# A change to a kernel

A Trainium2 kernel in raw Bass. Each change is traced through the code before it is run; then its result is given, and at the end why.

## The inputs

From the reference program:

~~~python
kernel_name = 'mk_flamingo_gated_d2_seqx_r8_975eb1'
~~~

The reference program's inputs, by name, type and shape:

~~~text
x: float32 [8, 128, 128]
ctx_1024: float32 [8, 128, 128]
g_xattn: float32 [2]
g_ffn: float32 [2]
L0_xattn_w_q: float32 [128, 128]
L0_xattn_b_q: float32 [128]
L0_xattn_w_k: float32 [128, 128]
L0_xattn_b_k: float32 [128]
L0_xattn_w_v: float32 [128, 128]
L0_xattn_b_v: float32 [128]
L0_xattn_w_o: float32 [128, 128]
L0_xattn_b_o: float32 [128]
L0_ffn_w_gate: float32 [512, 128]
L0_ffn_w_up: float32 [512, 128]
L0_ffn_w_down: float32 [128, 512]
L1_xattn_Wq: float32 [128, 128]
L1_xattn_bq: float32 [128]
L1_xattn_Wk: float32 [128, 128]
L1_xattn_bk: float32 [128]
L1_xattn_Wv: float32 [128, 128]
L1_xattn_bv: float32 [128]
L1_xattn_Wo: float32 [128, 128]
L1_xattn_bo: float32 [128]
L1_ffn_Wg: float32 [16, 128]
L1_ffn_We_gate: float32 [16, 64, 128]
L1_ffn_We_up: float32 [16, 64, 128]
L1_ffn_We_down: float32 [16, 128, 64]
L1_ffn_Ws_gate: float32 [256, 128]
L1_ffn_Ws_up: float32 [256, 128]
L1_ffn_Ws_down: float32 [128, 256]
L1_ffn_Wsg: float32 [1, 128]
~~~

## The kernel

This version passes the check below. Parts that the changes do not touch are left out, as marked.

~~~python
from contextlib import ExitStack
import numpy as np
import concourse.bass as bass
from concourse import mybir
F32 = mybir.dt.float32
BF16 = mybir.dt.bfloat16
ALU = mybir.AluOpType
ACT = mybir.ActivationFunctionType
AX = mybir.AxisListType
B, S, D = 8, 128, 128
H, DK = 16, 8
NG, NJ = 8, 2
Q_PART = (0, 0, 1, 0, 2, 1, 1, 2)
K_PART = (0, 1, 0, 2, 0, 1, 2, 1)
NB = 4
VH = 8 * 128
DIAG = 128 + DK
INNER = 512
KEYS = 8
HALF = 4
NE, HID, SHARED = 16, 64, 256
NR = NE + 1
NC = (NE * HID + SHARED) // 128
SCALE = float(DK) ** -0.5
EPS = 1e-5
QMIN = 1e-5
MAGIC = 1.5 * 2.0 ** 23
MASKED = -1e30
A_WQ, A_WK, A_WV, A_WO, A_ID, A_BO, A_BV = (128 * k for k in range(7))
A_BQ, A_BK, A_GX, A_GF = 896, 897, 898, 900
A_COLS = 902
L_WQ, L_WK, L_WV, L_WO, L_MK, L_MV = (128 * k for k in range(6))
L_BQ, L_BK, L_BV = 768, 769, 770
L_COLS = 771
def build(nc, x, ctxT, aw, rows, fw, lw, sel, ew, out):
    es = ExitStack()
    with es:
        def sb(name, shape, dt=F32):
            return es.enter_context(nc.sbuf_tensor(name, shape, dt))
        def sem(name):
            return es.enter_context(nc.semaphore(name))
        bank = [es.enter_context(nc.psum_tensor(f"bank{i}", [128, 512], F32)) for i in range(8)]
        x_all = sb("x_all", [128, B * D])
# ... lines 44 to 49 left out
        identb = sb("identb", [128, 128], BF16)
# ... lines 51 to 55 left out
        stats = sb("stats", [128, B * 6])
        mv = sb("mv", [128, B * 2])
        ve = sb("ve", [128, B])
        mhalf = sb("mhalf", [128, B])
        rstd = sb("rstd", [128, B])
        ident = a[:, A_ID:A_ID + 128]
        values = sb("values", [128, B * D])
        vm = sb("vm", [128, VH + VH + 128])
        W = HALF * 128
# ... lines 65 to 81 left out
        fclip = sb("fclip", [128, 3])
# ... lines 83 to 87 left out
        f_xn = kxf[:, 0:B * D]
        f_t = kxf[:, B * D:2 * B * D]
        f_xq = sb("f_xq", [128, B * D], BF16)
        f_a = sb("f_a", [128, 3, B])
        f_deq = sb("f_deq", [128, 2, B])
        f_xqT = sb("f_xqT", [128, B * S], BF16)
# ... lines 94 to 134 left out
            n4r t4p t4s lgp lgs r_top r_two r_rest r_chosen r_le r_ex r_exc r_den r_rden r_wt r_split wTp wTs
            e_Gp e_gp e_up e_silr e_tr e_hr e_yp e_res""".split()
        sm = {n: sem(n) for n in names}
        block = es.enter_context(nc.Block())
        def diagonal(u, half):
            at = u * VH + 64 * half
            return vm[:, at:at + 8 * DIAG].rearrange("p (h e) -> p h e", e=DIAG)[:, :, 0:DK]
        def tok(t, n, w=128):
            return t[:, bass.ts(n, w)]
        STEPS2 = 4
        @block.sync
        def _(sp):
            sp.dma_start(x_all[:, :], x).then_inc(sm["ld_x"], 16)
            sp.dma_start(a[:, :], aw).then_inc(sm["ld_a"], 16)
            sp.dma_start(fws[:, :], fw).then_inc(sm["ld_f"], 16)
            for s in range(2):
                sp.wait_ge(sm["p_lo"], 2 * s + 1)
                sp.wait_ge(sm["kx_zero1" if s else "kx_zero"], 1)
                for r in range(8):
                    for j in range(NJ):
                        sp.dma_start(kx[16 * r + 8 * j:16 * r + 8 * j + 8, :, j, s * W:(s + 1) * W],
                                     parts[64 * j:64 * j + 64, 2 * s, K_PART[r], :]).then_inc(sm[f"packed_k{s}"], 16)
            sp.dma_start(ews[:, :], ew).then_inc(sm["ld_e"], 16)
            for s in range(2):
                sp.wait_ge(sm["e_res"], s + 1)
                sp.dma_start(out[:, s * W:(s + 1) * W], x_all[:, s * W:(s + 1) * W]).then_inc(sm["stored"], 16)
            sp.wait_ge(sm["stored"], 32)
        @block.gpsimd
        def _(pool):
            nc.gpsimd.memset(identb[:, :], 0.0).then_inc(sm["ident_ok"], 1)
            nc.gpsimd.memset(maskb[:, :], 0.0).then_inc(sm["ident_ok"], 1)
            pool.wait_ge(sm["ident_ok"], 2)
            nc.gpsimd.affine_select(out=identb[:, :], in_=identb[:, :], compare_op=ALU.not_equal, fill=1.0,
                                    base=0, pattern=[[-1, 128]], channel_multiplier=1).then_inc(sm["ident_ok"], 1)
            nc.gpsimd.affine_select(out=maskb[:, :], in_=maskb[:, :], compare_op=ALU.is_ge, fill=MASKED,
                                    base=0, pattern=[[-1, 128]], channel_multiplier=1).then_inc(sm["ident_ok"], 1)
            nc.gpsimd.memset(ones_row[:, :], 1.0).then_inc(sm["const_ok"], 1)
            nc.gpsimd.memset(ones_sq[:, :], 1.0).then_inc(sm["const_ok"], 1)
            nc.gpsimd.memset(mhalf[:, :], -0.5).then_inc(sm["const_ok"], 1)
            nc.gpsimd.memset(top2[:, :, :], 3e38).then_inc(sm["const_ok"], 1)
            pool.wait_ge(sm["const_ok"], 4)
            def rstd_of(r):
                pool.wait_ge(sm["ln_mv"], 8 * (r + 1))
                nc.gpsimd.tensor_scalar(ve[:, :], mv[:, :].rearrange("p (b t) -> p b t", t=2)[:, :, 1], EPS, None,
                                        ALU.add).then_inc(sm["ln_ve"], 1)
                pool.wait_ge(sm["ln_ve"], r + 1)
                nc.gpsimd.tensor_tensor(rstd[:, :], ve[:, :], mhalf[:, :], ALU.pow).then_inc(sm["ln_rstd"], 1)
            nc.gpsimd.memset(vm[:, :], 0.0).then_inc(sm["vm_zero"], 1)
            rstd_of(0)
            pool.wait_ge(sm["vm_zero"], 1)
            for u in range(2):
                nc.gpsimd.memset(diagonal(u, 1 - u), 1.0).then_inc(sm["vm_ok"], 1)
            def pack_queries(s):
                pool.wait_ge(sm["p_lo"], 2 * s + 2)
                for r in range(8):
                    pool.dma_start(qx[16 * r:16 * r + 16, :, s * W:(s + 1) * W],
                                   parts[:, 2 * s + 1, Q_PART[r], :]).then_inc(sm[f"packed_q{s}"], 16)
            nc.gpsimd.memset(kx[:, :, :, W:2 * W].bitcast(F32), 0.0).then_inc(sm["kx_zero1"], 1)
            pool.wait_ge(sm["gbo_ok"], 1)
            pool.wait_ge(sm["a_xn"], 2)
            nc.gpsimd.tensor_tensor(x_all[:, :].rearrange("p (b d) -> p b d", d=D),
                                    x_all[:, :].rearrange("p (b d) -> p b d", d=D),
                                    gbo[:, :].unsqueeze(1).to_broadcast([128, B, D]), ALU.add).then_inc(sm["x_bo"], 1)
            pack_queries(0)
            pack_queries(1)
            pool.wait_ge(sm["w_scale"], 1)
            for m in range(3):
                nc.gpsimd.tensor_scalar(fq32[:, bass.ts(m, INNER)], fws[:, bass.ts(m, INNER)], fscale[:, m:m + 1],
                                        MAGIC, ALU.mult, ALU.add).then_inc(sm["w_r32"], 1)
            for m in range(3):
                pool.wait_ge(sm["w_r32"], m + 1)
                nc.gpsimd.tensor_scalar(fq32[:, bass.ts(m, INNER)], fq32[:, bass.ts(m, INNER)], MAGIC, 1.0,
                                        ALU.subtract, ALU.min).then_inc(sm["w_clipd"], 1)
            for m in range(3):
                pool.wait_ge(sm["w_clipd"], m + 1)
                nc.gpsimd.tensor_scalar(fq[:, m, :], fq32[:, bass.ts(m, INNER)], -1.0, None,
                                        ALU.max).then_inc(sm["w_q"], 1)
            rstd_of(1)
            rstd_of(2)
            rstd_of(3)
        @block.scalar
        def _(act):
            act.dma_start(cT[:, 0:W], ctxT[:, 0:W]).then_inc(sm["ld_c"], 16)
            act.dma_start(cT[:, W:2 * W], ctxT[:, W:2 * W]).then_inc(sm["ld_c"], 16)
            act.dma_start(bo[:, :], rows).then_inc(sm["ld_r"], 16)
            act.dma_start(lws[:, :], lw).then_inc(sm["ld_l"], 16)
            act.dma_start(sels[:, :], sel).then_inc(sm["ld_s"], 16)
            act.wait_ge(sm["ld_a"], 16)
            nc.scalar.activation(tg[:, :], a[:, A_GX:A_GX + 4], ACT.Tanh).then_inc(sm["gates_ok"], 1)
            act.wait_ge(sm["gates_ok"], 1)
            nc.scalar.activation(gbo[:, :], a[:, A_BO:A_BO + D], ACT.Copy, scale=tg[:, 0:1]).then_inc(sm["gbo_ok"], 1)
            def project_copy(m):
                bias = a[:, A_BQ:A_BQ + 1] if m % 2 else a[:, A_BK:A_BK + 1]
                act.wait_ge(sm["p_proj"], m + 1)
                nc.scalar.activation(parts[:, m, 0, :], bank[m][:, :], ACT.Identity, bias=bias).then_inc(sm["p_hi"], 1)
                nc.scalar.activation(full[:, m, :], bank[m][:, :], ACT.Identity, bias=bias).then_inc(sm["p_full"], 1)
            def xT_copy(s):
                act.wait_ge(sm["a_xT"], s + 1)
                nc.scalar.activation(xnT[:, s, :], bank[6 + s][:, :], ACT.Copy).then_inc(sm["a_xTs"], 1)
            project_copy(0)
            xT_copy(0)
# ... lines 236 to 239 left out
            def sums_copy(n, u):
                act.wait_ge(sm["a_PV"], 4 * n + 2 * u + 2)
                nc.scalar.activation(lsum[64 * u:64 * u + 64, :], bank[6 + u][64 - 64 * u:128 - 64 * u, 0:S],
                                     ACT.Copy).then_inc(sm["a_ls"], 1)
            def exp(n, j, first=False):
                act.wait_ge(sm["a_sub"], 4 * n + j + 1)
                if not first:
                    act.wait_ge(sm["a_T"], 4 * n + j - 3)
                nc.scalar.activation(pr[:, j, :], sx[:, j, :], ACT.Exp, scale=SCALE).then_inc(sm["a_exp"], 1)
            def masked_values(n, u, first=False):
                if not first:
                    act.wait_ge(sm["a_PV"], 4 * n - 2 + 2 * u)
                nc.scalar.activation(diagonal(u, u), values[:, bass.ds(n * D + 64 * u, 64)]
                                     .rearrange("p (h e) -> p h e", e=DK), ACT.Copy).then_inc(sm["a_vm"], 1)
            def attn(n, first, last):
                def pT_copy(j):
                    act.wait_ge(sm["a_T"], 4 * n + j + 1)
                    if not first or j >= 2:
                        act.wait_ge(sm["a_PV"], 4 * n + j - 1)
                    nc.scalar.activation(pT[:, j % 2, :], bank[4 + j % 2][:, :], ACT.Copy).then_inc(sm["a_Ts"], 1)
                pT_copy(0)
                exp(n, 3, first)
                pT_copy(1)
                masked_values(n, 1, first)
                if not last:
                    exp(n + 1, 0)
                pT_copy(2)
                if not last:
                    exp(n + 1, 1)
                pT_copy(3)
                sums_copy(n, 0)
                if not last:
                    masked_values(n + 1, 0)
                    exp(n + 1, 2)
                sums_copy(n, 1)
            for j in range(3):
                exp(0, j, True)
            act.wait_ge(sm["v_ok"], 2)
            act.wait_ge(sm["vm_ok"], 2)
            masked_values(0, 0, True)
            attn(0, True, False)
            with act.Fori(1, B - 1) as n:
                attn(n, False, False)
            attn(B - 1, False, True)
            act.wait_ge(sm["f_xqTp"], 1)
            nc.scalar.activation(f_xqT[:, :], bank[0][:, :].bitcast(BF16), ACT.Copy).then_inc(sm["f_xqTs"], 1)
            act.wait_ge(sm["f_deqr"], 2)
            def silu(n, u):
                act.wait_ge(sm["f_gp"], n + 1)
                nc.scalar.activation(f_sil[:, u, :], bank[1 + u][:, :], ACT.Silu,
                                     scale=f_deq[:, 0, bass.ds(n, 1)]).then_inc(sm["f_silr"], 1)
            def hidden_scale(n, u):
                act.wait_ge(sm["f_hstep"], STEPS2 * n + 3)
                nc.scalar.activation(f_ht[:, u, :], f_h[:, u, :], ACT.Identity,
                                     scale=f_ah[:, u, 2:3]).then_inc(sm["f_htr"], 1)
            def hT_copy(n, u):
                act.wait_ge(sm["f_hTp"], n + 1)
                nc.scalar.activation(f_hqT[:, u, :], bank[5][:, :].bitcast(BF16)[:, 0:INNER],
                                     ACT.Copy).then_inc(sm["f_hTs"], 1)
            def ffn(n, u, first, last):
                if not last:
                    silu(n + 1, 1 - u)
                hidden_scale(n, u)
                if not first:
                    hT_copy(n - 1, 1 - u)
            silu(0, 0)
            ffn(0, 0, True, False)
            with act.Fori(0, B // 2 - 1) as i:
                ffn(2 * i + 1, 1, False, False)
                ffn(2 * i + 2, 0, False, False)
            ffn(B - 1, 1, False, True)
            hT_copy(B - 1, 1)
            for s in range(2):
                act.wait_ge(sm["t3p"], s + 1)
                nc.scalar.activation(nT3[:, s, :], bank[s][:, :], ACT.Copy).then_inc(sm["t3s"], 1)
            for s in range(2):
                act.wait_ge(sm["q3p"], s + 1)
                nc.scalar.activation(q3[:, s, :], bank[s][:, :], ACT.Identity,
                                     bias=lws[:, L_BQ:L_BQ + 1]).then_inc(sm["q3s"], 1)
# ... lines 319 to 321 left out
            for s in range(2):
                act.wait_ge(sm["pt3p"], s + 1)
                nc.scalar.activation(pT3[:, s, :], bank[s][:, :], ACT.Copy).then_inc(sm["pt3s"], 1)
            for s in range(2):
                act.wait_ge(sm["ot3p"], s + 1)
                nc.scalar.activation(oT3[:, s, :], bank[s][:, :], ACT.Identity,
                                     bias=lws[:, L_BV:L_BV + 1]).then_inc(sm["ot3s"], 1)
            for s in range(2):
                act.wait_ge(sm["t4p"], s + 1)
                nc.scalar.activation(nT4[:, s, :], bank[s][:, :], ACT.Copy).then_inc(sm["t4s"], 1)
            act.wait_ge(sm["lgp"], 1)
            nc.scalar.activation(lg[:, :, :], bank[4][:, 0:B * NR].rearrange("p (b e) -> p b e", e=NR),
                                 ACT.Copy).then_inc(sm["lgs"], 1)
            act.wait_ge(sm["r_le"], 2)
            nc.scalar.activation(ex[:, :, :], le[:, :, :], ACT.Exp).then_inc(sm["r_ex"], 1)
            for s in range(2):
                act.wait_ge(sm["wTp"], s + 1)
                nc.scalar.activation(wT[:, s * W:(s + 1) * W], bank[5 + s][:, :].bitcast(BF16)[0:3 * NR, 0:W],
                                     ACT.Copy).then_inc(sm["wTs"], 1)
            for k in range(2 * NC):
                act.wait_ge(sm["e_gp"], k + 1)
                if k >= 2:
                    act.wait_ge(sm["e_tr"], k - 1)
                nc.scalar.activation(e_sil[:, k % 2, :], bank[k % 2][:, :], ACT.Silu).then_inc(sm["e_silr"], 1)
        @block.vector
        def _(dve):
            V = nc.vector
            def aggregate(r):
                dve.wait_ge(sm["ln_stats"], B * (r + 1))
                for b in range(B):
                    V.bn_aggr(mv[:, 2 * b:2 * b + 2], stats[:, 6 * b:6 * b + 6]).then_inc(sm["ln_mv"], 1)
                dve.wait_ge(sm["ln_mv"], B * (r + 1))
                dve.wait_ge(sm["ln_rstd"], r + 1)
            def normalize(dst, n):
                return V.tensor_scalar(dst, tok(x_all, n), mv[:, bass.ds(2 * n, 1)], rstd[:, bass.ds(n, 1)],
                                       ALU.subtract, ALU.mult)
            V.memset(kx[:, :, :, 0:W].bitcast(F32), 0.0).then_inc(sm["kx_zero"], 1)
            dve.wait_ge(sm["ld_x"], 16)
            for b in range(B):
                V.bn_stats(stats[:, 6 * b:6 * b + 6], x_all[:, b * D:(b + 1) * D]).then_inc(sm["ln_stats"], 1)
            aggregate(0)
            def normalize_half(s):
                for b in range(HALF):
                    last = normalize(xn[:, s, b * D:(b + 1) * D], HALF * s + b)
                last.then_inc(sm["a_xn"], 1)
            def split(m):
                dve.wait_ge(sm["p_full"], m + 1)
                V.tensor_tensor(rest1[:, m, :], full[:, m, :], parts[:, m, 0, :], ALU.subtract).then_inc(sm["p_r1"], 1)
                dve.wait_ge(sm["p_r1"], m + 1)
                V.tensor_copy(parts[:, m, 1, :], rest1[:, m, :]).then_inc(sm["p_mid"], 1)
                dve.wait_ge(sm["p_mid"], m + 1)
                V.tensor_tensor(parts[:, m, 2, :], rest1[:, m, :], parts[:, m, 1, :],
                                ALU.subtract).then_inc(sm["p_lo"], 1)
            normalize_half(0)
            split(0)
            normalize_half(1)
            split(1)
            for s in range(2):
                dve.wait_ge(sm["v_proj"], s + 1)
                V.tensor_tensor(values[:, s * W:(s + 1) * W].rearrange("p (b d) -> p b d", d=D),
                                bank[4 + s][:, :].rearrange("p (b d) -> p b d", d=D),
                                a[:, A_BV:A_BV + D].unsqueeze(1).to_broadcast([128, HALF, D]),
                                ALU.add).then_inc(sm["v_ok"], 1)
            split(2)
            split(3)
            dve.wait_ge(sm["ld_f"], 16)
            V.tensor_reduce(fabs[:, :], fws[:, :].rearrange("p (m n) -> p m n", m=3), AX.X, ALU.add,
                            apply_absolute_value=True).then_inc(sm["w_abs"], 1)
            dve.wait_ge(sm["w_sum"], 1)
            V.tensor_scalar(fmean[:, :], bank[0][:, 0:3], 1.0 / (INNER * D), None, ALU.mult).then_inc(sm["w_mean"], 1)
            dve.wait_ge(sm["w_mean"], 1)
            V.tensor_scalar(fclip[:, :], fmean[:, :], QMIN, None, ALU.max).then_inc(sm["w_clip"], 1)
            dve.wait_ge(sm["w_clip"], 1)
            V.reciprocal(fscale[:, :], fclip[:, :]).then_inc(sm["w_scale"], 1)
            V.tensor_tensor(fdown[:, :], fclip[:, 2:3], tg[:, 2:3], ALU.mult).then_inc(sm["w_deq"], 1)
            dve.wait_ge(sm["ld_l"], 16)
            for s in range(2):
                dve.wait_ge(sm["k3p"], s + 1)
                V.scalar_tensor_tensor(kb[:, s, :].rearrange("p (b t) -> p b t", b=HALF),
                                       bank[6 + s][:, :].rearrange("p (b t) -> p b t", b=HALF), lws[:, L_BK:L_BK + 1],
                                       lws[:, L_MK:L_MK + S].unsqueeze(1).to_broadcast([128, HALF, S]),
                                       ALU.add, ALU.mult).then_inc(sm["k3s"], 1)
                dve.wait_ge(sm["v3p"], s + 1)
                V.tensor_tensor(vb[:, s, :].rearrange("p (b t) -> p b t", b=HALF),
# ... lines 406 to 408 left out
            def heads_out(n):
                dve.wait_ge(sm["a_ls"], 2 * n + 2)
                V.reciprocal(rl[:, :], lsum[:, :]).then_inc(sm["a_rl"], 1)
                dve.wait_ge(sm["a_rl"], n + 1)
                for u in range(2):
                    V.tensor_tensor(oT[64 * u:64 * u + 64, :], bank[6 + u][64 * u:64 * u + 64, 0:S],
                                    rl[64 * u:64 * u + 64, :], ALU.mult).then_inc(sm["a_on"], 1)
            def residual(n):
                dve.wait_ge(sm["a_y"], n + 1)
                V.scalar_tensor_tensor(tok(x_all, n), bank[7][:, S:2 * S], tg[:, 0:1], tok(x_all, n),
                                       ALU.mult, ALU.add).then_inc(sm["a_res"], 1)
            def layer_stats(n):
                dve.wait_ge(sm["a_res"], n + 1)
                V.bn_stats(tok(stats, n, 6), tok(x_all, n)).then_inc(sm["ln_stats"], 1)
            def attn(n, before, before2):
                def top(j):
                    dve.wait_ge(sm["a_S"], 4 * n + j + 1)
                    V.tensor_reduce(mx[:, j, :], bank[j][:, :].rearrange("p (h k) -> p h k", h=4), AX.X,
                                    ALU.max).then_inc(sm["a_mx"], 1)
                def sub(j):
                    dve.wait_ge(sm["a_mx"], 4 * n + j + 1)
                    if before:
                        dve.wait_ge(sm["a_exp"], 4 * n + j - 3)
                    V.tensor_tensor(sx[:, j, :].rearrange("p (h k) -> p h k", h=4),
                                    bank[j][:, :].rearrange("p (h k) -> p h k", h=4),
                                    mx[:, j, :].unsqueeze(2).to_broadcast([128, 4, S]),
                                    ALU.subtract).then_inc(sm["a_sub"], 1)
                top(0)
                sub(0)
                top(1)
                sub(1)
                top(2)
                if before2:
                    residual(n - 2)
                sub(2)
                if before2:
                    layer_stats(n - 2)
                top(3)
                sub(3)
                if before:
                    heads_out(n - 1)
            dve.wait_ge(sm["x_bo"], 1)
            attn(0, False, False)
            attn(1, True, False)
            with dve.Fori(2, B) as n:
                attn(n, True, True)
            residual(B - 2)
            layer_stats(B - 2)
            heads_out(B - 1)
            residual(B - 1)
            layer_stats(B - 1)
            aggregate(1)
            xn_b = f_xn.rearrange("p (b d) -> p b d", d=D)
            for b in range(B):
                last = normalize(f_xn[:, b * D:(b + 1) * D], b)
            last.then_inc(sm["f_xstep"], 1)
            dve.wait_ge(sm["f_xstep"], 1)
            V.tensor_reduce(f_a[:, 0, :], xn_b, AX.X, ALU.max, apply_absolute_value=True).then_inc(sm["f_xstep"], 1)
            dve.wait_ge(sm["f_xstep"], 2)
            V.tensor_scalar(f_a[:, 1, :], f_a[:, 0, :], QMIN, 1.0 / 127.0, ALU.max, ALU.mult)\
                .then_inc(sm["f_xstep"], 1)
            dve.wait_ge(sm["f_xstep"], 3)
            V.reciprocal(f_a[:, 2, :], f_a[:, 1, :]).then_inc(sm["f_xstep"], 1)
            V.tensor_scalar(f_deq[:, 0, :], f_a[:, 1, :], fclip[:, 0:1], None, ALU.mult).then_inc(sm["f_deqr"], 1)
            V.tensor_scalar(f_deq[:, 1, :], f_a[:, 1, :], fclip[:, 1:2], None, ALU.mult).then_inc(sm["f_deqr"], 1)
            dve.wait_ge(sm["f_xstep"], 4)
            V.tensor_tensor(f_t.rearrange("p (b d) -> p b d", d=D), xn_b,
                            f_a[:, 2, :].unsqueeze(2).to_broadcast([128, B, D]), ALU.mult).then_inc(sm["f_xstep"], 1)
            dve.wait_ge(sm["f_xstep"], 5)
            V.tensor_scalar(f_xq[:, :], f_t, MAGIC, MAGIC, ALU.add, ALU.subtract).then_inc(sm["f_xqr"], 1)
            def hidden_round(n, u):
                dve.wait_ge(sm["f_htr"], n + 1)
                V.tensor_scalar(f_hq[:, u, :], f_ht[:, u, :], MAGIC, MAGIC,
                                ALU.add, ALU.subtract).then_inc(sm["f_hqr"], 1)
            def ffn_residual(n, u):
                dve.wait_ge(sm["f_yp"], n + 1)
                V.scalar_tensor_tensor(tok(x_all, n), bank[6 + u][:, 0:D], f_ah[:, u, 3:4], tok(x_all, n),
                                       ALU.mult, ALU.add).then_inc(sm["f_res"], 1)
            def ffn_stats(n):
                dve.wait_ge(sm["f_res"], n + 1)
                V.bn_stats(tok(stats, n, 6), tok(x_all, n)).then_inc(sm["ln_stats"], 1)
            def ffn(n, u, before, before2):
                at = lambda k: STEPS2 * n + k
                dve.wait_ge(sm["f_up"], n + 1)
                dve.wait_ge(sm["f_silr"], n + 1)
                V.scalar_tensor_tensor(f_h[:, u, :], bank[3 + u][:, :], f_deq[:, 1, bass.ds(n, 1)], f_sil[:, u, :],
                                       ALU.mult, ALU.mult).then_inc(sm["f_hr"], 1)
                if before2:
                    ffn_residual(n - 2, u)
                dve.wait_ge(sm["f_hr"], n + 1)
                V.tensor_reduce(f_ah[:, u, 0:1], f_h[:, u, :], AX.X, ALU.max,
                                apply_absolute_value=True).then_inc(sm["f_hstep"], 1)
                if before2:
                    ffn_stats(n - 2)
                dve.wait_ge(sm["f_hstep"], at(1))
                V.tensor_scalar(f_ah[:, u, 1:2], f_ah[:, u, 0:1], QMIN, 1.0 / 127.0, ALU.max, ALU.mult)\
                    .then_inc(sm["f_hstep"], 1)
                if before:
                    hidden_round(n - 1, 1 - u)
                dve.wait_ge(sm["f_hstep"], at(2))
                V.reciprocal(f_ah[:, u, 2:3], f_ah[:, u, 1:2]).then_inc(sm["f_hstep"], 1)
                V.tensor_scalar(f_ah[:, u, 3:4], f_ah[:, u, 1:2], fdown[:, 0:1], None, ALU.mult).then_inc(sm["f_hstep"], 1)
            dve.wait_ge(sm["w_deq"], 1)
            ffn(0, 0, False, False)
            ffn(1, 1, True, False)
            with dve.Fori(0, B // 2 - 1) as i:
                ffn(2 * i + 2, 0, True, True)
                ffn(2 * i + 3, 1, True, True)
            hidden_round(B - 1, 1)
            dve.wait_ge(sm["f_hstep"], STEPS2 * B)
            for n in (B - 2, B - 1):
                ffn_residual(n, n % 2)
                ffn_stats(n)
            aggregate(2)
            for s in range(2):
                for b in range(HALF):
                    last = normalize(n3[:, s, b * D:(b + 1) * D], HALF * s + b)
                last.then_inc(sm["n3r"], 1)
            for s in range(2):
                dve.wait_ge(sm["s3p"], s + 1)
                sc = bank[2 + s][:, :].rearrange("p (b j h) -> p b h j", b=HALF, h=H)
                V.tensor_reduce(m3[:, s, :].rearrange("p (b h) -> p b h", h=H), sc, AX.X, ALU.max).then_inc(sm["m3r"], 1)
            for s in range(2):
                dve.wait_ge(sm["m3r"], s + 1)
                V.tensor_tensor(s3[:, s, :].rearrange("p (b j h) -> p b j h", b=HALF, h=H),
                                bank[2 + s][:, :].rearrange("p (b j h) -> p b j h", b=HALF, h=H),
                                m3[:, s, :].rearrange("p (b h) -> p b h", h=H).unsqueeze(2)
                                .to_broadcast([128, HALF, KEYS, H]), ALU.subtract).then_inc(sm["s3r"], 1)
            for s in range(2):
                dve.wait_ge(sm["p3r"], s + 1)
                V.tensor_reduce(m3[:, s, :].rearrange("p (b h) -> p b h", h=H),
                                p3[:, s, :].rearrange("p (b j h) -> p b h j", b=HALF, h=H), AX.X,
                                ALU.add).then_inc(sm["l3r"], 1)
            for s in range(2):
                dve.wait_ge(sm["l3r"], s + 1)
                V.reciprocal(l3[:, s, :], m3[:, s, :]).then_inc(sm["r3r"], 1)
            for s in range(2):
                dve.wait_ge(sm["o3p"], s + 1)
                dve.wait_ge(sm["r3r"], s + 1)
                V.tensor_tensor(o3[:, s, :].rearrange("p (n e) -> p n e", e=DK),
                                bank[4 + s][:, :].rearrange("p (n e) -> p n e", e=DK),
                                l3[:, s, :].unsqueeze(2).to_broadcast([128, HALF * H, DK]),
                                ALU.mult).then_inc(sm["o3r"], 1)
            for s in range(2):
                dve.wait_ge(sm["y3p"], s + 1)
                xs = x_all[:, s * W:(s + 1) * W]
                V.scalar_tensor_tensor(xs, bank[6 + s][:, :], tg[:, 1:2], xs, ALU.mult, ALU.add).then_inc(sm["x3r"], 1)
            for b in range(B):
                dve.wait_ge(sm["x3r"], b // HALF + 1)
                V.bn_stats(stats[:, 6 * b:6 * b + 6], x_all[:, b * D:(b + 1) * D]).then_inc(sm["ln_stats"], 1)
            aggregate(3)
            for s in range(2):
                for b in range(HALF):
                    last = normalize(n4[:, s, b * D:(b + 1) * D], HALF * s + b)
                last.then_inc(sm["n4r"], 1)
            dve.wait_ge(sm["const_ok"], 4)
            dve.wait_ge(sm["lgs"], 1)
            for b in range(B):
                V.max(top8[:, b, :], lg[:, b, 0:NE]).then_inc(sm["r_top"], 1)
            dve.wait_ge(sm["r_top"], B)
            V.tensor_copy(top2[:, :, 0:2], top8[:, :, 0:2]).then_inc(sm["r_two"], 1)
            V.tensor_tensor(le[:, :, 0:NE], lg[:, :, 0:NE], top8[:, :, 0:1].to_broadcast([128, B, NE]),
                            ALU.subtract).then_inc(sm["r_le"], 1)
            V.tensor_scalar(le[:, :, NE:NR], lg[:, :, NE:NR], -1.0, None, ALU.mult).then_inc(sm["r_le"], 1)
            dve.wait_ge(sm["r_two"], 1)
            for b in range(B):
# ... lines 575 to 578 left out
            dve.wait_ge(sm["r_ex"], 1)
            V.tensor_tensor(exc[:, :, 0:NE], ex[:, :, 0:NE], chosen[:, :, :], ALU.mult).then_inc(sm["r_exc"], 1)
            V.tensor_scalar(den[:, :, 1:2], ex[:, :, NE:NR], 1.0, None, ALU.add).then_inc(sm["r_den"], 1)
            V.memset(exc[:, :, NE:NR], 1.0).then_inc(sm["r_exc"], 1)
            dve.wait_ge(sm["r_exc"], 2)
            V.tensor_reduce(den[:, :, 0:1], exc[:, :, 0:NE], AX.X, ALU.add).then_inc(sm["r_den"], 1)
            dve.wait_ge(sm["r_den"], 2)
            V.reciprocal(rden[:, :, :], den[:, :, :]).then_inc(sm["r_rden"], 1)
            dve.wait_ge(sm["r_rden"], 1)
            V.tensor_tensor(wt[:, :, 0:NE], exc[:, :, 0:NE], rden[:, :, 0:1].to_broadcast([128, B, NE]),
                            ALU.mult).then_inc(sm["r_wt"], 1)
            V.tensor_tensor(wt[:, :, NE:NR], exc[:, :, NE:NR], rden[:, :, 1:2], ALU.mult).then_inc(sm["r_wt"], 1)
            dve.wait_ge(sm["r_wt"], 2)
            V.tensor_copy(whi[:, :, 0, :], wt[:, :, :]).then_inc(sm["r_split"], 1)
            dve.wait_ge(sm["r_split"], 1)
            V.tensor_tensor(wr1[:, :, :], wt[:, :, :], whi[:, :, 0, :], ALU.subtract).then_inc(sm["r_split"], 1)
            dve.wait_ge(sm["r_split"], 2)
            V.tensor_copy(whi[:, :, 1, :], wr1[:, :, :]).then_inc(sm["r_split"], 1)
            dve.wait_ge(sm["r_split"], 3)
            V.tensor_tensor(whi[:, :, 2, :], wr1[:, :, :], whi[:, :, 1, :], ALU.subtract).then_inc(sm["r_split"], 1)
            for k in range(2 * NC):
                s, c, u = k // NC, k % NC, k % 2
                dve.wait_ge(sm["e_silr"], k + 1)
                dve.wait_ge(sm["e_up"], k + 1)
                V.tensor_tensor(e_t[:, u, :], e_sil[:, u, :], bank[2 + u][:, :], ALU.mult).then_inc(sm["e_tr"], 1)
                dve.wait_ge(sm["e_tr"], k + 1)
                dve.wait_ge(sm["e_Gp"], k + 1)
# ... lines 606 to 614 left out
        def _(pe):
# ... lines 616 to 619 left out
            def q_proj(s):
                pe.wait_ge(sm["a_xn"], s + 1)
                for b in range(HALF):
                    last = nc.tensor.transpose(bank[6 + s][:, b * S:(b + 1) * S], xn[:, s, b * D:(b + 1) * D], ident)
                last.then_inc(sm["a_xT"], 1)
                pe.wait_ge(sm["a_xTs"], s + 1)
                mm(bank[2 * s + 1][:, :], a[:, A_WQ:A_WQ + D], xnT[:, s, :], start=True, stop=True)\
                    .then_inc(sm["p_proj"], 1)
            def k_proj(s):
                mm(bank[2 * s][:, :], a[:, A_WK:A_WK + D], cT[:, s * W:(s + 1) * W], start=True, stop=True)\
                    .then_inc(sm["p_proj"], 1)
# ... lines 631 to 653 left out
            def y_proj(n):
                pe.wait_ge(sm["a_on"], 2 * n + 2)
                mm(bank[7][:, S:2 * S], oT[:, :], a[:, A_WO:A_WO + D], start=True, stop=True).then_inc(sm["a_y"], 1)
            def score(n, j, first):
                if not first:
                    pe.wait_ge(sm["a_sub"], 4 * n + j - 3)
                else:
                    pe.wait_ge(sm["p_full"], j + 1)
                mm(bank[j][:, :], identb[:, :], maskb[:, :].unsqueeze(1).to_broadcast([128, 4, S]),
                   start=True, stop=False)
                for t in range(2):
                    last = mm(bank[j][:, t * 2 * S:(t + 1) * 2 * S], qx[:, 2 * j + t, bass.ts(n, S)],
                              kx[:, 2 * j + t, :, bass.ts(n, S)], start=False, stop=(t == 1))
                last.then_inc(sm["a_S"], 1)
            def attn(n, first, last_one):
                def next_score(j):
                    if not last_one:
                        score(n + 1, j, False)
                def transposes(j):
                    pe.wait_ge(sm["a_exp"], 4 * n + j + 1)
                    if not first or j >= 2:
                        pe.wait_ge(sm["a_Ts"], 4 * n + j - 1)
                    for g in range(4):
                        last = nc.tensor.transpose(bank[4 + j % 2][:, g * S:(g + 1) * S],
                                                   pr[:, j, g * S:(g + 1) * S], ident)
                    last.then_inc(sm["a_T"], 1)
                def pv(j):
                    u = j // 2
                    pe.wait_ge(sm["a_Ts"], 4 * n + j + 1)
                    if j % 2 == 0:
                        pe.wait_ge(sm["a_vm"], 2 * n + u + 1)
                        if not first:
                            if u == 0:
                                pe.wait_ge(sm["a_on"], 2 * n - 1)
                            else:
                                pe.wait_ge(sm["a_res"], n)
                    for g in range(4):
                        h = 4 * j + g
                        last = mm(bank[6 + u][:, 0:S], vm[:, h * 128:(h + 1) * 128], pT[:, j % 2, g * S:(g + 1) * S],
                                  start=(h % 8 == 0), stop=(h % 8 == 7))
                    last.then_inc(sm["a_PV"], 1)
                transposes(0)
                next_score(0)
                transposes(1)
                next_score(1)
                pv(0)
                if not first:
                    y_proj(n - 1)
                transposes(2)
                next_score(2)
                pv(1)
                transposes(3)
                next_score(3)
                pv(2)
                pv(3)
# ... lines 709 to 716 left out
            attn(0, True, False)
            with pe.Fori(1, HALF - 1) as n:
                attn(n, False, False)
            pe.wait_ge(sm["packed_k1"], 16 * 16)
            pe.wait_ge(sm["packed_q1"], 16 * 8)
            with pe.Fori(HALF - 1, B - 1) as n:
                attn(n, False, False)
            attn(B - 1, False, True)
            y_proj(B - 1)
            pe.wait_ge(sm["f_xqr"], 1)
            for b in range(B):
                last = nc.tensor.transpose(bank[0][:, :].bitcast(BF16)[:, b * S:(b + 1) * S],
                                           f_xq[:, b * D:(b + 1) * D], identb[:, :])
            last.then_inc(sm["f_xqTp"], 1)
            pe.wait_ge(sm["f_xqTs"], 1)
            pe.wait_ge(sm["w_q"], 3)
            def gate_up(n, u, first):
                if not first:
                    pe.wait_ge(sm["f_silr"], n - 1)
                    pe.wait_ge(sm["f_hr"], n - 1)
                mm(bank[1 + u][:, :], f_xqT[:, bass.ts(n, S)], fq[:, 0, :], start=True, stop=True).then_inc(sm["f_gp"], 1)
                mm(bank[3 + u][:, :], f_xqT[:, bass.ts(n, S)], fq[:, 1, :], start=True, stop=True).then_inc(sm["f_up"], 1)
            def down(n, u, before, before2):
                pe.wait_ge(sm["f_hqr"], n + 1)
                if before:
                    pe.wait_ge(sm["f_hTs"], n)
                for c in range(4):
                    last = nc.tensor.transpose(bank[5][:, :].bitcast(BF16)[:, c * S:(c + 1) * S],
                                               f_hq[:, u, c * 128:(c + 1) * 128], identb[:, :])
                last.then_inc(sm["f_hTp"], 1)
                pe.wait_ge(sm["f_hTs"], n + 1)
                if before2:
                    pe.wait_ge(sm["f_res"], n - 1)
                for c in range(4):
                    last = mm(bank[6 + u][:, 0:D], f_hqT[:, u, c * S:(c + 1) * S], fq[:, 2, c * D:(c + 1) * D],
                              start=(c == 0), stop=(c == 3))
                last.then_inc(sm["f_yp"], 1)
            gate_up(0, 0, True)
            gate_up(1, 1, True)
            gate_up(2, 0, False)
            down(0, 0, False, False)
            gate_up(3, 1, False)
            down(1, 1, True, False)
            with pe.Fori(1, (B - 4) // 2 + 1) as i:
                gate_up(2 * i + 2, 0, False)
                down(2 * i, 0, True, True)
                gate_up(2 * i + 3, 1, False)
                down(2 * i + 1, 1, True, True)
            down(B - 2, 0, True, True)
            down(B - 1, 1, True, True)
            hb = lambda s, b: slice((HALF * s + b) * S, (HALF * s + b + 1) * S)
            pe.wait_ge(sm["k3s"], 2)
            pe.wait_ge(sm["v3s"], 2)
# ... lines 770 to 841 left out
            def expert(c):
                return [ews[:, (3 * c + m) * 128:(3 * c + m + 1) * 128] for m in range(3)]
# ... lines 844 to 856 left out
def kernel(**inputs):
# ... lines 858 to 862 left out
    def jdg(w):
        return w.reshape(NG, NJ, DK, -1).transpose(1, 2, 0, 3).reshape(D, -1)
    def all_rows(v):
        return np.broadcast_to(v.reshape(1, -1), (128, v.size))
    def chunks(w):
        return w.reshape(-1, 128, D).transpose(2, 0, 1)
    def down_chunks(w):
        return w.T.reshape(-1, 128, D).transpose(1, 0, 2)
# ... lines 871 to 884 left out
    sel = np.tile((np.arange(NR)[:, None] == owner[None, :]), (3, 1)).astype(ml_dtypes.bfloat16)
# ... lines 886 to 894 left out
    args = {k[3:]: nc.dram_tensor(k, v.shape, mybir.dt.from_np(v.dtype), kind="ExternalInput").ap()
            for k, v in arrays.items()}
    out = nc.dram_tensor("out_x", (S, B * D), F32, kind="ExternalOutput").ap()
# ... lines 898 to 901 left out
~~~

## The check

Each version is built for the chip and then run in the instruction-level simulator with its race detector on. The run must end, and the outputs must be finite and agree with the reference within bounds. A version can fail by a data race, a semaphore race, a deadlock, NaN or inf, wrong values, a read of memory that it has not written, or a refusal by the build. The simulator fills memory that was never written with NaN and refuses most reads of bytes that still belong to an earlier tile. The race detector takes semaphore waits and drains, with what follows from them, as order. Queue order serves between TensorE's matmuls and transposes, except in the row-tile case below; on another engine it does not order a compute instruction's write after an earlier compute instruction's read, whatever the distance. It also counts as data races, when nothing orders them, two engines on one PSUM bank and 32-partition quadrant, reads included; two matmuls from different row tiles of one tiling mode into one bank and quadrant; and two Pool instructions in which different Q7 cores both read or both write the same 16 partitions, the cores being counted from each operand's start partition. A wait on an engine's compute instruction covers its earlier compute instructions. Most reads of SBUF or PSUM bytes last written under another tensor's name are refused, padding included.

## Change 1, to the kernel above

~~~diff
--- before.py
+++ after.py
@@ -141,6 +141,7 @@
             return vm[:, at:at + 8 * DIAG].rearrange("p (h e) -> p h e", e=DIAG)[:, :, 0:DK]
         def tok(t, n, w=128):
             return t[:, bass.ts(n, w)]
+        XSTEPS = 5
         STEPS2 = 4
         @block.sync
         def _(sp):
@@ -173,14 +174,15 @@
             nc.gpsimd.memset(mhalf[:, :], -0.5).then_inc(sm["const_ok"], 1)
             nc.gpsimd.memset(top2[:, :, :], 3e38).then_inc(sm["const_ok"], 1)
             pool.wait_ge(sm["const_ok"], 4)
-            def rstd_of(r):
-                pool.wait_ge(sm["ln_mv"], 8 * (r + 1))
-                nc.gpsimd.tensor_scalar(ve[:, :], mv[:, :].rearrange("p (b t) -> p b t", t=2)[:, :, 1], EPS, None,
+            def rstd_of(r, s):
+                hs = slice(s * HALF, (s + 1) * HALF)
+                pool.wait_ge(sm["ln_mv"], HALF * (2 * r + s + 1))
+                nc.gpsimd.tensor_scalar(ve[:, hs], mv[:, :].rearrange("p (b t) -> p b t", t=2)[:, hs, 1], EPS, None,
                                         ALU.add).then_inc(sm["ln_ve"], 1)
-                pool.wait_ge(sm["ln_ve"], r + 1)
-                nc.gpsimd.tensor_tensor(rstd[:, :], ve[:, :], mhalf[:, :], ALU.pow).then_inc(sm["ln_rstd"], 1)
-            nc.gpsimd.memset(vm[:, :], 0.0).then_inc(sm["vm_zero"], 1)
-            rstd_of(0)
+                pool.wait_ge(sm["ln_ve"], 2 * r + s + 1)
+                nc.gpsimd.tensor_tensor(rstd[:, hs], ve[:, hs], mhalf[:, hs], ALU.pow).then_inc(sm["ln_rstd"], 1)
+            rstd_of(0, 0)
+            rstd_of(0, 1)
             pool.wait_ge(sm["vm_zero"], 1)
             for u in range(2):
                 nc.gpsimd.memset(diagonal(u, 1 - u), 1.0).then_inc(sm["vm_ok"], 1)
@@ -209,9 +211,9 @@
                 pool.wait_ge(sm["w_clipd"], m + 1)
                 nc.gpsimd.tensor_scalar(fq[:, m, :], fq32[:, bass.ts(m, INNER)], -1.0, None,
                                         ALU.max).then_inc(sm["w_q"], 1)
-            rstd_of(1)
-            rstd_of(2)
-            rstd_of(3)
+            for r in range(1, 4):
+                for s in range(2):
+                    rstd_of(r, s)
         @block.scalar
         def _(act):
             act.dma_start(cT[:, 0:W], ctxT[:, 0:W]).then_inc(sm["ld_c"], 16)
@@ -281,9 +283,10 @@
             with act.Fori(1, B - 1) as n:
                 attn(n, False, False)
             attn(B - 1, False, True)
-            act.wait_ge(sm["f_xqTp"], 1)
-            nc.scalar.activation(f_xqT[:, :], bank[0][:, :].bitcast(BF16), ACT.Copy).then_inc(sm["f_xqTs"], 1)
-            act.wait_ge(sm["f_deqr"], 2)
+            def xqT_copy(s):
+                act.wait_ge(sm["f_xqTp"], s + 1)
+                nc.scalar.activation(f_xqT[:, s * W:(s + 1) * W], bank[0][:, :].bitcast(BF16)[:, s * W:(s + 1) * W],
+                                     ACT.Copy).then_inc(sm["f_xqTs"], 1)
             def silu(n, u):
                 act.wait_ge(sm["f_gp"], n + 1)
                 nc.scalar.activation(f_sil[:, u, :], bank[1 + u][:, :], ACT.Silu,
@@ -302,11 +305,17 @@
                 hidden_scale(n, u)
                 if not first:
                     hT_copy(n - 1, 1 - u)
+            xqT_copy(0)
+            act.wait_ge(sm["f_deqr"], 2)
             silu(0, 0)
             ffn(0, 0, True, False)
-            with act.Fori(0, B // 2 - 1) as i:
+            ffn(1, 1, False, False)
+            xqT_copy(1)
+            act.wait_ge(sm["f_deqr"], 4)
+            with act.Fori(1, B // 2 - 1) as i:
+                ffn(2 * i, 0, False, False)
                 ffn(2 * i + 1, 1, False, False)
-                ffn(2 * i + 2, 0, False, False)
+            ffn(B - 2, 0, False, False)
             ffn(B - 1, 1, False, True)
             hT_copy(B - 1, 1)
             for s in range(2):
@@ -346,21 +355,24 @@
         @block.vector
         def _(dve):
             V = nc.vector
-            def aggregate(r):
-                dve.wait_ge(sm["ln_stats"], B * (r + 1))
-                for b in range(B):
+            def aggregate(r, s):
+                dve.wait_ge(sm["ln_stats"], HALF * (2 * r + s + 1))
+                for b in range(s * HALF, (s + 1) * HALF):
                     V.bn_aggr(mv[:, 2 * b:2 * b + 2], stats[:, 6 * b:6 * b + 6]).then_inc(sm["ln_mv"], 1)
-                dve.wait_ge(sm["ln_mv"], B * (r + 1))
-                dve.wait_ge(sm["ln_rstd"], r + 1)
+            def wait_rstd(r, s):
+                dve.wait_ge(sm["ln_mv"], HALF * (2 * r + s + 1))
+                dve.wait_ge(sm["ln_rstd"], 2 * r + s + 1)
             def normalize(dst, n):
                 return V.tensor_scalar(dst, tok(x_all, n), mv[:, bass.ds(2 * n, 1)], rstd[:, bass.ds(n, 1)],
                                        ALU.subtract, ALU.mult)
             V.memset(kx[:, :, :, 0:W].bitcast(F32), 0.0).then_inc(sm["kx_zero"], 1)
             dve.wait_ge(sm["ld_x"], 16)
-            for b in range(B):
-                V.bn_stats(stats[:, 6 * b:6 * b + 6], x_all[:, b * D:(b + 1) * D]).then_inc(sm["ln_stats"], 1)
-            aggregate(0)
+            for s in range(2):
+                for b in range(s * HALF, (s + 1) * HALF):
+                    V.bn_stats(stats[:, 6 * b:6 * b + 6], x_all[:, b * D:(b + 1) * D]).then_inc(sm["ln_stats"], 1)
+                aggregate(0, s)
             def normalize_half(s):
+                wait_rstd(0, s)
                 for b in range(HALF):
                     last = normalize(xn[:, s, b * D:(b + 1) * D], HALF * s + b)
                 last.then_inc(sm["a_xn"], 1)
@@ -452,30 +464,40 @@
             attn(1, True, False)
             with dve.Fori(2, B) as n:
                 attn(n, True, True)
+            aggregate(1, 0)
             residual(B - 2)
             layer_stats(B - 2)
+            def x_normalize(s):
+                wait_rstd(1, s)
+                for b in range(s * HALF, (s + 1) * HALF):
+                    last = normalize(f_xn[:, b * D:(b + 1) * D], b)
+                last.then_inc(sm["f_xstep"], 1)
+            def x_quantize(s):
+                hs = slice(s * HALF, (s + 1) * HALF)
+                at = lambda k: XSTEPS * s + k
+                cols = lambda t: t[:, s * W:(s + 1) * W]
+                seqs = lambda t: cols(t).rearrange("p (b d) -> p b d", d=D)
+                dve.wait_ge(sm["f_xstep"], at(1))
+                V.tensor_reduce(f_a[:, 0, hs], seqs(f_xn), AX.X, ALU.max,
+                                apply_absolute_value=True).then_inc(sm["f_xstep"], 1)
+                dve.wait_ge(sm["f_xstep"], at(2))
+                V.tensor_scalar(f_a[:, 1, hs], f_a[:, 0, hs], QMIN, 1.0 / 127.0, ALU.max, ALU.mult)\
+                    .then_inc(sm["f_xstep"], 1)
+                dve.wait_ge(sm["f_xstep"], at(3))
+                V.reciprocal(f_a[:, 2, hs], f_a[:, 1, hs]).then_inc(sm["f_xstep"], 1)
+                V.tensor_scalar(f_deq[:, 0, hs], f_a[:, 1, hs], fclip[:, 0:1], None, ALU.mult).then_inc(sm["f_deqr"], 1)
+                V.tensor_scalar(f_deq[:, 1, hs], f_a[:, 1, hs], fclip[:, 1:2], None, ALU.mult).then_inc(sm["f_deqr"], 1)
+                dve.wait_ge(sm["f_xstep"], at(4))
+                V.tensor_tensor(seqs(f_t), seqs(f_xn), f_a[:, 2, hs].unsqueeze(2).to_broadcast([128, HALF, D]),
+                                ALU.mult).then_inc(sm["f_xstep"], 1)
+                dve.wait_ge(sm["f_xstep"], at(5))
+                V.tensor_scalar(cols(f_xq), cols(f_t), MAGIC, MAGIC, ALU.add, ALU.subtract).then_inc(sm["f_xqr"], 1)
+            x_normalize(0)
             heads_out(B - 1)
+            x_quantize(0)
             residual(B - 1)
             layer_stats(B - 1)
-            aggregate(1)
-            xn_b = f_xn.rearrange("p (b d) -> p b d", d=D)
-            for b in range(B):
-                last = normalize(f_xn[:, b * D:(b + 1) * D], b)
-            last.then_inc(sm["f_xstep"], 1)
-            dve.wait_ge(sm["f_xstep"], 1)
-            V.tensor_reduce(f_a[:, 0, :], xn_b, AX.X, ALU.max, apply_absolute_value=True).then_inc(sm["f_xstep"], 1)
-            dve.wait_ge(sm["f_xstep"], 2)
-            V.tensor_scalar(f_a[:, 1, :], f_a[:, 0, :], QMIN, 1.0 / 127.0, ALU.max, ALU.mult)\
-                .then_inc(sm["f_xstep"], 1)
-            dve.wait_ge(sm["f_xstep"], 3)
-            V.reciprocal(f_a[:, 2, :], f_a[:, 1, :]).then_inc(sm["f_xstep"], 1)
-            V.tensor_scalar(f_deq[:, 0, :], f_a[:, 1, :], fclip[:, 0:1], None, ALU.mult).then_inc(sm["f_deqr"], 1)
-            V.tensor_scalar(f_deq[:, 1, :], f_a[:, 1, :], fclip[:, 1:2], None, ALU.mult).then_inc(sm["f_deqr"], 1)
-            dve.wait_ge(sm["f_xstep"], 4)
-            V.tensor_tensor(f_t.rearrange("p (b d) -> p b d", d=D), xn_b,
-                            f_a[:, 2, :].unsqueeze(2).to_broadcast([128, B, D]), ALU.mult).then_inc(sm["f_xstep"], 1)
-            dve.wait_ge(sm["f_xstep"], 5)
-            V.tensor_scalar(f_xq[:, :], f_t, MAGIC, MAGIC, ALU.add, ALU.subtract).then_inc(sm["f_xqr"], 1)
+            aggregate(1, 1)
             def hidden_round(n, u):
                 dve.wait_ge(sm["f_htr"], n + 1)
                 V.tensor_scalar(f_hq[:, u, :], f_ht[:, u, :], MAGIC, MAGIC,
@@ -493,13 +515,9 @@
                 dve.wait_ge(sm["f_silr"], n + 1)
                 V.scalar_tensor_tensor(f_h[:, u, :], bank[3 + u][:, :], f_deq[:, 1, bass.ds(n, 1)], f_sil[:, u, :],
                                        ALU.mult, ALU.mult).then_inc(sm["f_hr"], 1)
-                if before2:
-                    ffn_residual(n - 2, u)
                 dve.wait_ge(sm["f_hr"], n + 1)
                 V.tensor_reduce(f_ah[:, u, 0:1], f_h[:, u, :], AX.X, ALU.max,
                                 apply_absolute_value=True).then_inc(sm["f_hstep"], 1)
-                if before2:
-                    ffn_stats(n - 2)
                 dve.wait_ge(sm["f_hstep"], at(1))
                 V.tensor_scalar(f_ah[:, u, 1:2], f_ah[:, u, 0:1], QMIN, 1.0 / 127.0, ALU.max, ALU.mult)\
                     .then_inc(sm["f_hstep"], 1)
@@ -507,20 +525,28 @@
                     hidden_round(n - 1, 1 - u)
                 dve.wait_ge(sm["f_hstep"], at(2))
                 V.reciprocal(f_ah[:, u, 2:3], f_ah[:, u, 1:2]).then_inc(sm["f_hstep"], 1)
+                if before2:
+                    ffn_residual(n - 2, u)
                 V.tensor_scalar(f_ah[:, u, 3:4], f_ah[:, u, 1:2], fdown[:, 0:1], None, ALU.mult).then_inc(sm["f_hstep"], 1)
+                if before2:
+                    ffn_stats(n - 2)
             dve.wait_ge(sm["w_deq"], 1)
             ffn(0, 0, False, False)
             ffn(1, 1, True, False)
-            with dve.Fori(0, B // 2 - 1) as i:
-                ffn(2 * i + 2, 0, True, True)
-                ffn(2 * i + 3, 1, True, True)
+            x_normalize(1)
+            x_quantize(1)
+            with dve.Fori(1, B // 2) as i:
+                ffn(2 * i, 0, True, True)
+                ffn(2 * i + 1, 1, True, True)
             hidden_round(B - 1, 1)
             dve.wait_ge(sm["f_hstep"], STEPS2 * B)
             for n in (B - 2, B - 1):
                 ffn_residual(n, n % 2)
                 ffn_stats(n)
-            aggregate(2)
-            for s in range(2):
+            for s in range(2):
+                aggregate(2, s)
+            for s in range(2):
+                wait_rstd(2, s)
                 for b in range(HALF):
                     last = normalize(n3[:, s, b * D:(b + 1) * D], HALF * s + b)
                 last.then_inc(sm["n3r"], 1)
@@ -556,8 +582,10 @@
             for b in range(B):
                 dve.wait_ge(sm["x3r"], b // HALF + 1)
                 V.bn_stats(stats[:, 6 * b:6 * b + 6], x_all[:, b * D:(b + 1) * D]).then_inc(sm["ln_stats"], 1)
-            aggregate(3)
-            for s in range(2):
+            for s in range(2):
+                aggregate(3, s)
+            for s in range(2):
+                wait_rstd(3, s)
                 for b in range(HALF):
                     last = normalize(n4[:, s, b * D:(b + 1) * D], HALF * s + b)
                 last.then_inc(sm["n4r"], 1)
@@ -723,11 +751,13 @@
                 attn(n, False, False)
             attn(B - 1, False, True)
             y_proj(B - 1)
-            pe.wait_ge(sm["f_xqr"], 1)
-            for b in range(B):
-                last = nc.tensor.transpose(bank[0][:, :].bitcast(BF16)[:, b * S:(b + 1) * S],
-                                           f_xq[:, b * D:(b + 1) * D], identb[:, :])
-            last.then_inc(sm["f_xqTp"], 1)
+            def xq_transposes(s):
+                pe.wait_ge(sm["f_xqr"], s + 1)
+                for b in range(s * HALF, (s + 1) * HALF):
+                    last = nc.tensor.transpose(bank[0][:, :].bitcast(BF16)[:, b * S:(b + 1) * S],
+                                               f_xq[:, b * D:(b + 1) * D], identb[:, :])
+                last.then_inc(sm["f_xqTp"], 1)
+            xq_transposes(0)
             pe.wait_ge(sm["f_xqTs"], 1)
             pe.wait_ge(sm["w_q"], 3)
             def gate_up(n, u, first):
@@ -755,8 +785,10 @@
             gate_up(1, 1, True)
             gate_up(2, 0, False)
             down(0, 0, False, False)
+            xq_transposes(1)
             gate_up(3, 1, False)
             down(1, 1, True, False)
+            pe.wait_ge(sm["f_xqTs"], 2)
             with pe.Fori(1, (B - 4) // 2 + 1) as i:
                 gate_up(2 * i + 2, 0, False)
                 down(2 * i, 0, True, True)
~~~

### Trace

1. The hunks in order:
 - A constant `XSTEPS = 5` is added.
 - Pool start: `rstd_of(r)` becomes `rstd_of(r, s)` over half slices of `ve`, `mv`, `rstd` and `mhalf`, with semaphores `ln_mv`, `ln_ve` and `ln_rstd`. The line `nc.gpsimd.memset(vm[:, :], 0.0).then_inc(sm["vm_zero"], 1)` is deleted.
 - Pool end: three calls become six, r = 1..3 and s = 0..1.
 - Scalar: `xqT_copy(s)` copies halves of bank 0 into `f_xqT`. `f_deqr` is waited at 2 and then 4. The loop is peeled by one pair.
 - Vector start: `aggregate(r, s)` and `wait_rstd(r, s)` over `stats` and `mv`.
 - Vector after attention: `x_normalize` and `x_quantize` by halves, on `f_xn`, `f_t`, `f_a`, `f_deq`, `f_xq` and `f_xstep`.
 - Vector `ffn`: `ffn_residual` moves to just before the write of `f_ah[:, u, 3:4]`, and `ffn_stats` to just after it. The second half's quantization goes between `ffn(1)` and the loop.
 - Vector norms 2 and 3: by halves.
 - TensorE: `xq_transposes(s)` on bank 0, and a wait `f_xqTs` 2 before the loop.

2. `XSTEPS`: per half, `f_xstep` gets one increment each from the last normalize, the reduce, the scale, the reciprocal and the multiply, which is 5. For s=1 `at(1)` = 6, and 5 + 1 = 6. The count agrees.

3. Statistics in round 0. DVE issues four `bn_stats` (`ln_stats` 4), waits `HALF * 1` = 4 and issues four `bn_aggr` (`ln_mv` 4). It then does four more of each, reaching 8. Pool's `rstd_of(0, 0)` waits `ln_mv` 4 and reads odd columns 1..7 of `mv`, while DVE may write columns 8..15. The bytes are disjoint. `ln_ve` goes to 1, and the pow makes `ln_rstd` 1. `rstd_of(0, 1)` waits 8 and gives `ln_rstd` 2. DVE's `wait_rstd(0, s)` asks for 1 and then 2. Each semaphore has one incrementing engine here, so these counts close.

4. The deleted memset. Who increments `vm_zero` now? After `rstd_of(0, 1)` Pool still executes `pool.wait_ge(sm["vm_zero"], 1)`. The old text had one printed increment of `vm_zero`, on the line just above `rstd_of(0)`, and the hunk removes it. No `+` line in any hunk puts a memset of `vm` or an increment of `vm_zero` on any engine. Could an unprinted line do it? Those lines are unchanged from a version where Pool's own memset alone was meant to satisfy a wait for 1. A second incrementer that nothing orders against Pool's increment or the wait would have let that same wait be met by different increments, which the check rejects, and that version passed. The wait therefore most likely has no increment to meet it.

5. What follows from Pool stopping there. Its queue holds, after the wait, the `vm_ok` memsets, the `kx_zero1` memset, the `x_bo` add, `pack_queries`, `w_q` and every later `rstd_of`.
 - DVE runs its splits and its prologue, but at `dve.wait_ge(sm["x_bo"], 1)` it needs Pool's add, so `attn(0, ...)` never starts and `a_sub` stays 0.
 - Scalar reaches `exp(0, 0, True)` and waits `a_sub` 1, which never comes. It would need `vm_ok` 2 afterwards as well.
 - SP waits `kx_zero1` in its s=1 pass and does not go on to load `ews` or store `out`.
 - TensorE needs packed queries for its scores, and later `a_exp`. The start of that section is partly left out, but `transposes(0)` waits `a_exp` 1 in any case.
 All five queues end in waits that depend on Pool.

6. Is there an earlier fault in the part that does run? Operands for `rstd_of(0, s)` are fp32 in SBUF and `mhalf` is complete by `const_ok` 4. `normalize_half(0)` reads `mv` and `rstd` of half 0 under `ln_mv` 4 and `ln_rstd` 1. `normalize_half(1)` runs under 8 and 2. Nothing reads `vm` before the stall, so its missing zeros are not reached.

7. The later places, briefly. `aggregate(1, 0)` follows the loop with `layer_stats` 0..5 done: `ln_stats` is 8 + 6 = 14 against a wait of 12. `x_normalize(0)` overwrites `kxf`, but `sub(3)` for n=7 comes after `a_S` 32, so every score has read `kx`.

8. Order around the second half. TensorE's `xq_transposes(1)` waits `f_xqr` 2. DVE gets there after `ffn(1, 1, True, False)`, which needs `f_up` 2, `f_silr` 2 and `f_htr` 1, all obtainable from `gate_up(1)` and Scalar's `ffn(0)`. Scalar's `silu(2)` needs `f_gp` 3, issued before the transposes, and its `hT_copy(0)` needs `down(0)`, also before them. No cycle appears. `gate_up(3)` reads sequence 3, in half 0, and sequence 4 comes after `f_xqTs` 2.

9. The moved residual. `ffn_residual(n - 2, u)` reads `f_ah[:, u, 3:4]` and the next DVE instruction writes `f_ah[:, u, 3:4]` with no wait between. Formerly the waits on `f_hr`, `at(1)` and `at(2)` stood between them, and `at(1)` covered the residual because the reduce came after it. Now, at n=2, the residual of n=0 is followed at once by the write. Under the stated check, queue order on this engine does not order a write after an earlier read. The Trainium skill's VectorE page, on the DRAIN, describes it as a start-to-start gap and not a visibility fence. This is a possible data race, but it lies after attention and cannot be reached with Pool stopped.

10. Ranking. The unmet `vm_zero` wait does not depend on the schedule and stops the run before attention begins. The `f_ah` race lies far behind it. The forecast is a run that stalls with Pool held at `pool.wait_ge(sm["vm_zero"], 1)` and the other engines waiting behind it.

Verdict before the run: it deadlocks (chance of passing: 2 in 100).

### Result

The version deadlocked.

~~~text
DeadlockException: Deadlock detected!
simulate(): machine quiescent with 11 timeline(s) still parked — deadlock:
  The program has branches, so an instruction said to be still to come may never run.
  Core 0: PL is stuck at I-122 (Memset, kernel.py:188): vm_zero (Sem135) is 0 and must be >= 1. Nothing found on this core adds to it.
  Core 0: ACT is stuck at I-214 (Activation, kernel.py:250): a_sub (Sem140) is 0 and must be >= 1. DVE I-597 (TensorTensor, kernel.py:444) would add 1, but comes 2 instructions after I-594, where DVE is stuck; 11 more instructions would add to it.
  Core 0: PE is stuck at I-1223 (EventSemaphore, just before kernel.py:690): packed_q0 (Sem129) is 0 and must be >= 128. PL I-129 (DMACopy, kernel.py:192) would add 16, but comes 5 instructions after I-122, where PL is stuck; 7 more instructions would add to it.
  Core 0: DVE is stuck at I-594 (EventSemaphore, just before kernel.py:438): x_bo (Sem134) is 0 and must be >= 1. PL I-127 (TensorTensor, kernel.py:197) would add 1, but comes 4 instructions after I-122
~~~

## Trying a fix

Step 4 found it: PL I-122 waits for `vm_zero` 1 at 0, and the message finds nothing adding to it, since the only printed incrementer was deleted. Restore the memset on Pool after the early `rstd_of` calls. Step 9's `f_ah` race also needs a wait on `f_res`.

~~~diff
--- before.py
+++ after.py
@@ -184,4 +184,5 @@
             rstd_of(0, 0)
             rstd_of(0, 1)
+            nc.gpsimd.memset(vm[:, :], 0.0).then_inc(sm["vm_zero"], 1)
             pool.wait_ge(sm["vm_zero"], 1)
             for u in range(2):
@@ -528,4 +529,5 @@
                 if before2:
                     ffn_residual(n - 2, u)
+                    dve.wait_ge(sm["f_res"], n - 1)
                 V.tensor_scalar(f_ah[:, u, 3:4], f_ah[:, u, 1:2], fdown[:, 0:1], None, ALU.mult).then_inc(sm["f_hstep"], 1)
                 if before2:
~~~

The memset brings `vm_zero` to 1 before its wait, so Pool can reach `x_bo` and the packing. Residual n - 2 brings `f_res` to n - 1, so the new wait orders its read before column 3 is rewritten, and it adds no cycle because `ffn_stats` already waited for that count. Attention and everything after it now run for the first time with the halves; a hidden race there, or one in left-out lines, is the main risk. Chance of passing: 87 in 100.

The patched version passed the check.

The pass confirms that `vm_zero` is now met and that the rest of the program, halves included, runs to its end; it was not run on a chip. The patch cures the stall with the zeros as well as the count. The new `f_res` wait gives up any overlap of the residual with the write of `f_ah[:, u, 3:4]`. No run tested that edit alone, so its need is not proven by a run.

## Why change 1 failed

A semaphore wait needs an increment that can reach its value; the code and the message give that rule. Before the change, Pool's own memset supplied it. The Trainium skill's page on debugging hangs lists unsatisfiable semaphore waits as a cause, so a chip would likely hang too (not run).

For `f_ah`, the check's rule on a write after an earlier read decides. Before the change the wait `at(1)` covered the read, as step 9 says, and so did the `f_res` wait in `ffn_stats`, which then came before the write.

The trace in hindsight. Step 4 decided it, and step 5 followed the stall to the `x_bo` and `a_sub` waits.

Step 4 judged an incrementer in the left-out lines unlikely by inference; the message bears that out. The PE stop, which step 5 left partly to unprinted lines, is at `packed_q0`.

The second fault, in step 9, was not reached in the failing run. The patched version does not have it, because a wait on `f_res` now stands between the read and the write. That the checker would have reported it is likely, but not run.

To carry over. When a change rewrites a block and removes an instruction that carries `then_inc`, search for every remaining wait on that semaphore and count whether its value can still be reached. When an instruction that reads a reused scalar column is moved, check that a wait that covers the read still stands before the next write of that column.
